# A change to a kernel

A Trainium2 kernel in Tile for eight cores. Each change is traced through the code before it is run; then its result is given, and at the end why.

## The inputs

From the reference program:

~~~python
kernel_name = 'mk_adj_preln_d4_adj_r2_dc1f47'
~~~

The reference program's inputs, by name, type and shape, before any split over the cores:

~~~text
x: bfloat16 [16, 512, 256]
adj: bfloat16 [16, 512, 512]
L0_gnn_W1: bfloat16 [512, 256]
L0_gnn_b1: bfloat16 [512]
L0_gnn_gamma: bfloat16 [512]
L0_gnn_beta: bfloat16 [512]
L0_gnn_W2: bfloat16 [256, 512]
L0_gnn_b2: bfloat16 [256]
L1_gnn_Wv: bfloat16 [256, 256]
L1_gnn_bv: bfloat16 [256]
L1_gnn_aw: bfloat16 [512, 1]
L1_gnn_ab: bfloat16 [1]
L1_gnn_Wk: bfloat16 [3, 256, 256]
L1_gnn_bk: bfloat16 [3, 256]
L2_gnn_Wp: bfloat16 [8, 256, 32]
L2_gnn_bp: bfloat16 [8, 32]
L2_gnn_C: bfloat16 [8, 32, 32]
L3_gnn_kernel: bfloat16 [256, 256]
~~~

## The kernel

This version passes the check below. Parts that the changes do not touch are left out, as marked.

~~~python
import concourse.bass as bass
from concourse import mybir
from concourse.masks import make_identity
ALU = mybir.AluOpType
AF = mybir.ActivationFunctionType
F32 = mybir.dt.float32
BF = mybir.dt.bfloat16
P = 128
N = 512
D = 256
NT = 4
EPS = 1e-5
# ... lines 13 to 45 stand in the diff
            nc.sync.dma_start(out=A[:, 2 * h : 2 * h + 2, :], in_=av[:, 2 * h : 2 * h + 2, :])
        nc.sync.dma_start(out=xb[:], in_=xv)
        return xb, A
    def load_weights(self):
        nc, wp, ins = self.nc, self.wp, self.ins
        w = {}
        def ld(name, shape, src, eng=None):
            t = wp.tile(shape, BF, name=name)
            (eng or nc.sync).dma_start(out=t[:], in_=src)
# ... lines 55 to 66 left out
        bkp = wp.tile([P, D], BF, name="bk")
# ... lines 68 to 71 left out
    def load_weights2(self, w):
        nc, wp, ins = self.nc, self.wp, self.ins
# ... lines 74 to 77 left out
        t = wp.tile([P, 2, 8, 32], BF, name="Wp")
# ... lines 79 to 84 left out
        bpp = wp.tile([P, D], BF, name="bprow")
# ... lines 86 to 88 left out
        bd = wp.tile([P, 2, P], BF, name="bd")
# ... lines 90 to 95 left out
    def consts(self, w):
        nc, wp = self.nc, self.wp
        idb = wp.tile([P, P], BF, name="idb")
        make_identity(nc, idb[:])
        ones = wp.tile([P, P], BF, name="ones")
        nc.gpsimd.memset(ones[:], 1.0)
        self.wsrc = wp.tile([P, 512], BF, name="wsrc")
        nc.vector.memset(self.wsrc[:], 0.0)
        self.zeros = wp.tile([P, D], BF, name="zeros")
        nc.gpsimd.memset(self.zeros[:], 0.0)
        nhalf = wp.tile([P, 4], F32, name="nhalf")
        nc.gpsimd.memset(nhalf[:], -0.5)
# ... lines 108 to 114 stand in the diff
        pt = self.mmT()
        for db in range(2):
            for fb in range(4):
                T.transpose(
                    pt[:, db * 512 + fb * P : db * 512 + fb * P + P],
                    w["W1"][:, fb, db * P : db * P + P],
                    self.idb[:],
                )
        S.copy(W1T[:].rearrange("p a b -> p (a b)"), pt[:])
# ... lines 124 to 130 stand in the diff
        G.tensor_copy(betf[:], w["bet"][:])
        inv = wp.tile([P, P], BF, name="invF")
        G.memset(inv[:], 1.0 / 512.0)
        betb = wp.tile([P, 4, P], BF, name="betb")
        for fb in range(4):
            G.tensor_scalar(betb[:, fb, :], self.ones[:], betf[:, fb : fb + 1], None, ALU.mult)
        W2T = wp.tile([P, 4, D], BF, name="W2T")
        W2g = wp.tile([P, 4, D], BF, name="W2g")
        pt = self.mmT()
# ... lines 140 to 149 left out
        pm = self.mm()
# ... lines 151 to 155 left out
        S.copy(mb[:], pm[:])
        W2c = wp.tile([P, 4, D], BF, name="W2c")
        for fb in range(4):
            G.tensor_tensor(W2c[:, fb, :], W2g[:, fb, :], mb[:, 0:D], ALU.subtract)
# ... lines 160 to 166 stand in the diff
            for db in range(2):
                T.transpose(
                    pt[:, kb * D + db * P : kb * D + db * P + P], w["Wv"][:, db, kb * P : kb * P + P], self.idb[:]
                )
        S.copy(WvT[:].rearrange("p a b -> p (a b)"), pt[:, 0 : 2 * D])
        bvf = wp.tile([P, 2], F32, name="bvf")
        G.tensor_copy(bvf[:], w["bv"][:])
# ... lines 174 to 176 left out
        pm = self.mm()
# ... lines 178 to 188 left out
        G.tensor_copy(abf[:], w["ab"][:])
        c0 = wp.tile([P, 1], F32, name="c0")
        G.tensor_tensor(c0[:], wa[:, 4:5], abf[:], ALU.add)
        waj = wp.tile([P, 2], BF, name="waj")
        G.tensor_copy(waj[:], wa[:, 0:4].rearrange("p (d j) -> p d j", j=2)[:, :, 0])
        wai = wp.tile([P, 2, P], BF, name="wai")
        for db in range(2):
            G.tensor_scalar(wai[:, db, :], self.ones[:], wa[:, 2 * db + 1 : 2 * db + 2], None, ALU.mult)
# ... lines 197 to 203 stand in the diff
        WpT = wp.tile([P, 2, D], BF, name="WpT")
        pt = self.mmT()
        for kb in range(2):
            for db in range(2):
                T.transpose(pt[:, kb * D + db * P : kb * D + db * P + P], Wp[:, db, kb * P : kb * P + P], self.idb[:])
        S.copy(WpT[:].rearrange("p a b -> p (a b)"), pt[:, 0 : 2 * D])
        pm = self.mm()
        for db in range(2):
            for kb in range(2):
                T.matmul(
                    pm[:, db * D + kb * P : db * D + kb * P + P], WpT[:, kb, db * P : db * P + P], w["bd"][:, kb, :],
                    start=True, stop=True,
                )
        WC = wp.tile([P, 2, D], BF, name="WC")
        S.copy(WC[:].rearrange("p a b -> p (a b)"), pm[:])
        pb = self.mm()
        for kb in range(2):
            T.matmul(pb[:, kb : kb + 1], w["bd"][:, kb, :], w["bp"][:, kb : kb + 1], start=True, stop=True)
        bcf = wp.tile([P, 2], F32, name="bcf")
        S.copy(bcf[:], pb[:, 0:2])
# ... lines 224 to 239 stand in the diff
                V.bn_aggr(mv[:, t, :], st[:, t, :])
            V.tensor_scalar(ve[:], mv[:, :, 1], EPS, None, ALU.add)
# ... lines 242 to 251 stand in the diff
            V.tensor_tensor(m2[:], mt[:], mt[:], ALU.mult)
            V.scalar_tensor_tensor(ve[:], ss[:], 1.0 / D, m2[:], ALU.mult, ALU.subtract)
            V.tensor_scalar(ve[:], ve[:], 0.0, EPS, ALU.max, ALU.add)
            G.tensor_tensor(rs[:], ve[:], self.nhalf[:], ALU.pow)
            mean = mt[:]
# ... lines 257 to 263 stand in the diff
                S.activation(
                    h[:, t, :], xin[:, t, :], AF.Relu, bias=nm[:, t : t + 1], scale=rs[:, t : t + 1], accum_out=acc
                )
            elif want_sum:
                V.scalar_tensor_tensor(h[:, t, :], cx[:, t, :], rs[:, t : t + 1], self.zeros[:], ALU.mult, ALU.max, accum_out=acc)
            else:
                V.tensor_scalar(h[:, t, :], cx[:, t, :], rs[:, t : t + 1], None, ALU.mult)
# ... lines 271 to 301 stand in the diff
            )
        pts = [self.mmT() for _ in range(2)]
        for e2 in range(2):
            pt = pts[e2]
            for c in range(NT):
                for k in range(2):
                    et = 2 * e2 + k
# ... lines 309 to 325 stand in the diff
        for c in range(NT):
            for et in range(NT):
                T.matmul(pd[:, c : c + 1], HT[:, et, c * P : c * P + P], AT[:, et, 0:1], start=et == 0, stop=et == 3)
# ... lines 329 to 361 stand in the diff
                T.matmul(pm[:], w["W1T"][:, db, fb * P : fb * P + P], gT[:, db, :], start=db == 0, stop=db == 1)
            if fb % 2 == 0:
                S.activation(r[:, fb, :], pm[:], AF.Relu, bias=w["b1f"][:, fb : fb + 1])
            else:
                V.tensor_scalar(r[:, fb, :], pm[:], w["b1f"][:, fb : fb + 1], 0.0, ALU.add, ALU.max)
        for fb in (0, 1, 2, 3):
            if fb % 2 == 0:
# ... lines 369 to 375 stand in the diff
                T.matmul(pst[:, c : c + 1], r[:, fb, c * P : c * P + P], self.ones[:, 0:1], start=fb == 0, stop=fb == 3)
# ... lines 377 to 392 stand in the diff
                c = 2 * c2 + k
                for fb in range(4):
                    T.matmul(pm[:, k * D : k * D + D], r[:, fb, c * P : c * P + P], w["W2c"][:, fb, :], start=fb == 0, stop=fb == 3)
# ... lines 396 to 404 stand in the diff
                c = 2 * c2 + k
                for ct in range(NT):
                    T.matmul(pm[:, k * D : k * D + D], K[:, ct, c * P : c * P + P], y[:, ct, :], start=ct == 0, stop=ct == 3)
            for k in range(2):
                c = 2 * c2 + k
                V.scalar_tensor_tensor(
                    x1[:, c, :], pm[:, k * D : k * D + D], dn[:, c : c + 1], xh[:, c, :], ALU.mult, ALU.add,
                    accum_out=sm[:, c : c + 1],
                )
# ... lines 414 to 448 stand in the diff
                for k in range(2):
                    t = 2 * t2 + k
                    o = pm[:, k * D : k * D + D]
                    if kk == 0:
                        T.matmul(o, self.ones[:], w["bk"][:, :], start=True, stop=False)
# ... lines 454 to 469 stand in the diff
                t = 2 * t2 + k
                for jt in range(NT):
                    T.matmul(pm[:, k * D : k * D + D], al[:, jt, t * P : t * P + P], z2[:, jt, :], start=jt == 0, stop=jt == 3)
# ... lines 473 to 481 stand in the diff
                t = 2 * t2 + k
                for jt in range(NT):
                    T.matmul(pm[:, k * D : k * D + D], al[:, jt, t * P : t * P + P], y1[:, jt, :], start=jt == 0, stop=jt == 3)
            for k in range(2):
                t = 2 * t2 + k
                V.scalar_tensor_tensor(xw0[:, t, :], pm[:, k * D : k * D + D], ri[:, t : t + 1], xw0[:, t, :], ALU.mult, ALU.add)
                V.scalar_tensor_tensor(
                    x2[:, t, :], xw0[:, t, :], 0.0, x1[:, t, :], ALU.max, ALU.add, accum_out=sm[:, t : t + 1]
                )
# ... lines 491 to 505 stand in the diff
                T.matmul(pm[:], Wp[:, db, kb * P : kb * P + P], hT[:, db, :], start=db == 0, stop=db == 1)
            S.activation(XpT[:, kb, :], pm[:], AF.Identity, bias=w["bpf"][:, kb : kb + 1])
            pd = self.mm()
# ... lines 509 to 515 stand in the diff
                t = 2 * t2 + k
                o = pm[:, k * D : k * D + D]
                T.matmul(o, self.ones[:], w["bprow"][:, :], start=True, stop=False)
# ... lines 519 to 533 stand in the diff
                        T.matmul(ps[:, k, :], XdT[qs, hg, mt * P : mt * P + P], XpT[qs, hg, :], start=True, stop=True, tile_position=(32 * q, 0))
                    prs = pr[:, 2 * pair : 2 * pair + 2, :]
                    V.tensor_tensor(prs, ps[:], AT[:, mt, :].unsqueeze(1).to_broadcast([P, 2, N]), ALU.mult)
                S.activation(th[:], pr[:], AF.Tanh)
# ... lines 538 to 548 stand in the diff
        for t in range(NT):
            V.scalar_tensor_tensor(
                x3[:, t, :], pt[:, t * D : t * D + D], 1.0, x2[:, t, :], ALU.mult, ALU.add, accum_out=sm[:, t : t + 1]
            )
# ... lines 553 to 572 stand in the diff
                t = 2 * t2 + k
                for fb in range(2):
                    T.matmul(pm[:, k * D : k * D + D], tT[:, fb, t * P : t * P + P], w["Kn"][:, fb, :], start=fb == 0, stop=fb == 1)
            for k in range(2):
                t = 2 * t2 + k
                S.activation(rl[:, t, :], pm[:, k * D : k * D + D], AF.Relu, scale=mk[:, t : t + 1])
                V.tensor_tensor(ob[:, t, :], rl[:, t, :], x3[:, t, :], ALU.add)
        return ob
    def ship(self, s, ob, nch):
        tc, nc = self.tc, self.nc
        ov = self.out.rearrange("(r s) (t p) d -> s p r t d", s=2, p=P)
        nb = NT // nch
        evc = [self.sp.tile([P, 8, nb, D], BF, name=f"ev{s}_{c}", tag=f"ev_{c}") for c in range(nch)]
        with tc.collective(replica_groups=[list(range(8))], shared_outs=[e[:] for e in evc], sems=nch) as cc:
            for c in range(nch):
                cc.remote_dma_broadcast_einops(
                    evc[c][:].rearrange("p r t d -> p r (t d)"),
                    ob[:, c * nb : (c + 1) * nb, :].rearrange("p t d -> p (t d)"),
                    remote_sem=cc.sems[c], repeat="R p f -> S p R f",
                )
            for c in range(nch):
                cc.wait_inc(cc.sems[c], 16, acquire=[evc[c][:]])
                for r in range(8):
                    nc.sync.dma_start(out=ov[s, :, r, c * nb : (c + 1) * nb], in_=evc[c][:, r])
def kernel(tc, ins, outs):
    nc = tc.nc
    PS = bass.MemoryType.PSUM
# ... lines 600 to 659 stand in the diff
~~~

## The check

Each version is built for the chip and then run in the instruction-level simulator with its race detector on. The run must end, and the outputs must be finite and agree with the reference within bounds. A version can fail by a data race, a semaphore race, a deadlock, NaN or inf, wrong values, a read of memory that it has not written, or a refusal by the build. The simulator fills memory that was never written with NaN and refuses most reads of bytes that still belong to an earlier tile. Tile gives a tile its slot at its first write; tiles of one tag take their slots in the order in which the code first writes them, while other ready work may be reordered; a deadlock over slots is found when the kernel is built. The race detector takes semaphore waits and drains, with what follows from them, as order. Queue order serves between TensorE's matmuls and transposes, except in the row-tile case below; on another engine it does not order a compute instruction's write after an earlier compute instruction's read, whatever the distance. It also counts as data races, when nothing orders them, two engines on one PSUM bank and 32-partition quadrant, reads included; two matmuls from different row tiles of one tiling mode into one bank and quadrant; and two Pool instructions in which different Q7 cores both read or both write the same 16 partitions, the cores being counted from each operand's start partition. A wait on an engine's compute instruction covers its earlier compute instructions. Most reads of SBUF or PSUM bytes last written under another tensor's name are refused, padding included.

## Change 1, to the kernel above

~~~diff
--- before.py
+++ after.py
@@ -13,33 +13,291 @@
 LEAD = ("core_a", "core_b", "hbm")
 def input_shard_spec():
     return {"x": (LEAD, None, None), "adj": (LEAD, None, None)}
+class _Lazy:
+    def __init__(self, h, chain=()):
+        self.h, self.chain = h, chain
+    def __getitem__(self, key):
+        return _Lazy(self.h, self.chain + (("get", key, None),))
+    def __getattr__(self, name):
+        return lambda *a, **k: _Lazy(self.h, self.chain + ((name, a, k),))
+    def on(self, ap):
+        for name, a, k in self.chain:
+            ap = ap[a] if name == "get" else getattr(ap, name)(*a, **k)
+        return ap
+class _Bank:
+    def __init__(self, wide, dt):
+        self.wide, self.dt = wide, dt
+        self.ops, self.where = [], None
+    def view(self, tiles, where):
+        t = tiles[where[0]]
+        if self.wide:
+            return t[:]
+        ap = t[:, where[1], :]
+        return ap if self.dt == F32 else ap.bitcast(self.dt)
+class _Op:
+    __slots__ = (
+        "eng", "fn", "args", "kw", "cost", "preds", "succs", "bank", "prio", "idx", "nleft", "ready", "end",
+        "start", "samp", "hook", "alloc",
+    )
+class _Eng:
+    def __init__(self, rec, eng, real):
+        self.rec, self.eng, self.real = rec, eng, real
+    def __getattr__(self, name):
+        return lambda *a, **k: self.rec.add(self.eng, getattr(self.real, name), name, a, k)
+class _Rec:
+    LAT = {"T": 190, "V": 190, "S": 190, "G": 130}
+    slack = 0
+    SELF = {"T": 0, "V": 60, "S": 60, "G": 70}
+    def __init__(self, tiles, arrive):
+        self.tiles, self.arrive = tiles, arrive
+        self.ops, self.w, self.r = [], {}, {}
+        self.samp = 0
+        self.banks = []
+    def bank(self, wide=False, dt=F32):
+        b = _Bank(wide, dt)
+        self.banks.append(b)
+        return _Lazy(b)
+    def region(self, ap):
+        if isinstance(ap, _Lazy):
+            b = ap.h
+            v = ap.on(b.view(self.tiles, (0, 0)))
+            key, base = id(b), b.view(self.tiles, (0, 0)).offset
+        else:
+            v, key, base = ap, ap.name, 0
+        esz = 2 if v.dtype == BF else 4
+        dims = list(v.ap)
+        row = dims[0][0]
+        off = (v.offset - (base if isinstance(ap, _Lazy) and row else 0)) % row if row else v.offset
+        ext = 1 + sum((n - 1) * abs(st) for st, n in dims[1:])
+        nel = 1
+        for st, n in dims[1:]:
+            nel *= n
+        return key, off * esz, (off + ext) * esz, nel, v
+    def add(self, eng, fn, name, a, k):
+        o = _Op()
+        o.eng, o.fn, o.args, o.kw = eng, fn, a, k
+        o.samp, o.idx, o.hook, o.alloc = self.samp, len(self.ops), None, False
+        outs, ins = [], []
+        for i, v in enumerate(a):
+            if hasattr(v, "rearrange") or isinstance(v, _Lazy):
+                (outs if i == 0 else ins).append(v)
+        for n, v in k.items():
+            if v is not None and (hasattr(v, "rearrange") or isinstance(v, _Lazy)):
+                (outs if n in ("out", "accum_out") else ins).append(v)
+        preds = {}
+        o.ready = 0
+        R = [self.region(v) for v in ins]
+        W = [self.region(v) for v in outs]
+        for key, lo, hi, _, _ in R:
+            hit = False
+            for l2, h2, p in self.w.get(key, ()):
+                if l2 < hi and lo < h2:
+                    preds[p.idx] = p
+                    hit = True
+            if not hit and key in self.arrive:
+                o.ready = max(o.ready, self.arrive[key](lo))
+        for key, lo, hi, _, _ in W:
+            for l2, h2, p in self.w.get(key, ()):
+                if l2 < hi and lo < h2:
+                    preds[p.idx] = p
+            for l2, h2, p in self.r.get(key, ()):
+                if l2 < hi and lo < h2:
+                    preds[p.idx] = p
+        for key, lo, hi, _, _ in R:
+            self.r.setdefault(key, []).append((lo, hi, o))
+        for key, lo, hi, _, _ in W:
+            lst = self.w.setdefault(key, [])
+            lst[:] = [e for e in lst if not (lo <= e[0] and e[1] <= hi)]
+            lst.append((lo, hi, o))
+            rl = self.r.get(key)
+            if rl:
+                rl[:] = [e for e in rl if not (lo <= e[0] and e[1] <= hi and e[2] is not o)]
+        if eng == "T" and isinstance(a[0], _Lazy) and "tile_position" not in k:
+            for p in reversed(a[0].h.ops):
+                if p.eng == "T":
+                    preds[p.idx] = p
+                    break
+        o.preds = [p for p in preds.values() if p is not o]
+        o.succs = []
+        for p in o.preds:
+            p.succs.append(o)
+        o.bank = []
+        for v in outs + ins:
+            if isinstance(v, _Lazy):
+                if not v.h.ops:
+                    o.alloc = True
+                if not v.h.ops or v.h.ops[-1] is not o:
+                    v.h.ops.append(o)
+                o.bank.append(v.h)
+        o.cost = self.cost(eng, name, a, k, R, W, ins, outs)
+        self.ops.append(o)
+        return o
+    def cost(self, eng, name, a, k, R, W, ins, outs):
+        n = W[0][3]
+        if eng == "T":
+            if n == 1 and name == "matmul":
+                return 26
+            if "tile_position" in k:
+                return 125
+            return int(n * 0.49) + 1
+        lz = any(isinstance(v, _Lazy) for v in ins)
+        nin = R[0][3] if R else n
+        ptr = sum(1 for r in R[1:] if r[3] == 1 and nin > 1)
+        n = max(n, nin)
+        b16 = all(r[4].dtype == BF for r in R if r[3] > 1) and W[0][4].dtype == BF
+        if eng == "V":
+            if n <= 16:
+                return 73
+            if name == "bn_stats":
+                return 335
+            if name == "bn_aggr":
+                return 75
+            if name == "scalar_tensor_tensor":
+                return int(65 + n / 0.96 + (60 if lz and ptr else 0))
+            if name == "tensor_tensor":
+                return int(65 + n / (1.92 if b16 and not lz else 0.96))
+            if lz:
+                return int(65 + n / (1.92 if R[0][4].dtype == BF else 0.96) + 60 * ptr)
+            return int(65 + n / (3.84 if b16 else 1.92) + 60 * min(ptr, 1))
+        if eng == "S":
+            c = n * 0.833 + (52 if lz else 94) + 93 * ptr
+            if k.get("accum_out") is not None:
+                c += 93
+            return int(c)
+        if k and False or (len(a) > 3 and a[3] == ALU.pow):
+            return 983
+        if n <= 16:
+            return 150
+        if name == "tensor_scalar":
+            return 450 + n
+        return int(120 + n * 1.96)
+    def order(self, bias):
+        for o in reversed(self.ops):
+            o.prio = o.cost + max((s.prio0 if False else s.prio + (self.LAT[o.eng] if s.eng != o.eng else self.SELF[o.eng]) for s in o.succs), default=0)
+        key = {o.idx: o.prio + bias[o.samp] for o in self.ops}
+        avail = {e: 9200 for e in "TVSG"}
+        cand = {e: [] for e in "TVSG"}
+        for o in self.ops:
+            o.nleft = len(o.preds)
+            if not o.nleft:
+                cand[o.eng].append(o)
+        free = {(p, q): 0 for p in range(len(self.tiles)) for q in range(2)}
+        left = {id(b): len(b.ops) for b in self.banks}
+        done = []
+        def place(b):
+            if b.wide:
+                ok = [p for p in range(len(self.tiles) - 1, -1, -1) if (p, 0) in free and (p, 1) in free]
+                if not ok:
+                    return None
+                p = min(ok, key=lambda p: max(free[(p, 0)], free[(p, 1)]))
+                return (p, 0), max(free[(p, 0)], free[(p, 1)])
+            if not free:
+                return None
+            ok = sorted(free, key=lambda w: (free[w] if free[w] > now[0] else 0, (w[0], 1 - w[1]) in free, w))
+            return ok[0], free[ok[0]]
+        now = [0]
+        total = len(self.ops)
+        while len(done) < total:
+            best = None
+            for e in "TVSG":
+                for o in cand[e]:
+                    t = max(avail[e], o.ready)
+                    if o.alloc:
+                        now[0] = t
+                        where = None
+                        for b in o.bank:
+                            if b.where is None:
+                                where = place(b)
+                        if where is None:
+                            continue
+                        t = max(t, where[1])
+                    kk = (t, -key[o.idx])
+                    if best is None or t < best[0]:
+                        best = (t, e)
+            assert best is not None, "no free bank"
+            t0, e = best
+            pick = None
+            for o in cand[e]:
+                t = max(avail[e], o.ready)
+                w = None
+                if o.alloc:
+                    now[0] = t
+                    for b in o.bank:
+                        if b.where is None:
+                            w = place(b)
+                            break
+                    if w is None:
+                        continue
+                    t = max(t, w[1])
+                if t <= t0 + self.slack and (pick is None or key[o.idx] > key[pick[0].idx]):
+                    pick = (o, t, w)
+            o, t, w = pick
+            cand[e].remove(o)
+            if o.alloc:
+                for b in o.bank:
+                    if b.where is None:
+                        b.where = w[0]
+                        if b.wide:
+                            del free[(w[0][0], 0)], free[(w[0][0], 1)]
+                        else:
+                            del free[w[0]]
+            o.start, o.end = t, t + o.cost
+            avail[e] = o.end
+            done.append(o)
+            for b in o.bank:
+                left[id(b)] -= 1 if True else 0
+            for b in set(o.bank):
+                if all(x.nleft == -1 or x is o for x in b.ops):
+                    lat = 190 if o.eng != "T" else 0
+                    for q in (0, 1) if b.wide else (b.where[1],):
+                        free[(b.where[0], q)] = max(x.end for x in b.ops) + lat
+            o.nleft = -1
+            for s in o.succs:
+                s.nleft -= 1
+                s.ready = max(s.ready, o.end + (self.LAT[o.eng] if s.eng != o.eng else self.SELF[o.eng]))
+                if s.nleft == 0:
+                    cand[s.eng].append(s)
+        self.sim_end = max(o.end for o in done)
+        return done
+    def emit(self, done):
+        fix = lambda v: v.on(v.h.view(self.tiles, v.h.where)) if isinstance(v, _Lazy) else v
+        for o in done:
+            o.fn(*[fix(v) for v in o.args], **{n: fix(v) for n, v in o.kw.items()})
+            if o.hook:
+                o.hook()
 class _Kern:
-    def __init__(self, tc, ins, out, wp, sp, big, psm, psa):
+    def __init__(self, tc, ins, out, wp, sp, tiles):
         self.tc, self.nc, self.ins, self.out = tc, tc.nc, ins, out
-        self.wp, self.sp, self.big = wp, sp, big
-        self.psm, self.psa = psm, psa
-        self.cur = 0
-        self.wide = True
-        self.rr = [0, 0]
-    def spin(self, t, n):
-        for _ in range(n):
-            self.nc.tensor.matmul(t[:, 0:512], self.wsrc[:, 0:P], self.wsrc[:], start=True, stop=True)
-    def bank(self):
-        c = self.cur
-        self.rr[c] += 1
-        return self.wide and self.rr[c] % 3 == 0
-    def mm(self, name="mm"):
-        if self.bank():
-            return self.psa[self.cur].tile([P, 512], F32, name=name, tag="ps")
-        return self.psm[self.cur].tile([P, 512], F32, name=name, tag="mm")
-    def mmT(self, name="mmT"):
-        if self.bank():
-            return self.psa[self.cur].tile([P, 1024], BF, name=name, tag="ps")
-        return self.psm[self.cur].tile([P, 1024], BF, name=name, tag="mm")
+        self.wp, self.sp = wp, sp
+        nc = tc.nc
+        self.store = {}
+        self.rec = _Rec(tiles, {})
+        self.T, self.V = _Eng(self.rec, "T", nc.tensor), _Eng(self.rec, "V", nc.vector)
+        self.S, self.G = _Eng(self.rec, "S", nc.scalar), _Eng(self.rec, "G", nc.gpsimd)
+    def buf(self, shape, dt, name=None, tag=None):
+        tag = tag or name
+        n = 1
+        for d in shape[1:]:
+            n *= d
+        nb = n * (2 if dt == BF else 4)
+        if tag not in self.store:
+            self.store[tag] = (self.sp.tile([P, nb // 4 if nb % 4 == 0 else nb], F32 if nb % 4 == 0 else BF, name=tag), nb)
+        t, have = self.store[tag]
+        assert have == nb, tag
+        ap = t[:]
+        if dt != F32:
+            ap = ap.bitcast(dt)
+        if len(shape) == 3:
+            ap = ap.rearrange("p (a b) -> p a b", b=shape[2])
+        return ap
+    def mm(self, wide=False):
+        return self.rec.bank(wide)
+    def mmT(self):
+        return self.rec.bank(False, BF)
     def load_sample(self, s):
         nc, sp = self.nc, self.sp
-        xb = sp.tile([P, NT, D], BF, name=f"xb{s}")
-        A = sp.tile([P, NT, N], BF, name=f"A{s}")
+        xb = self.buf([P, NT, D], BF, name=f"xb{s}")
+        A = self.buf([P, NT, N], BF, name=f"A{s}")
         xv = self.ins["x"][s].rearrange("(t p) d -> p t d", p=P)
         av = self.ins["adj"][s].rearrange("(t p) e -> p t e", p=P)
         for h in range(2):
@@ -108,7 +366,7 @@
         self.idb, self.ones, self.nhalf = idb, ones, nhalf
     def prep_L0a(self, w):
         nc, wp = self.nc, self.wp
-        T, V, S, G = nc.tensor, nc.vector, nc.scalar, nc.gpsimd
+        T, V, S, G = self.T, self.V, self.S, self.G
         b1f = wp.tile([P, 4], F32, name="b1f")
         G.tensor_copy(b1f[:], w["b1"][:])
         W1T = wp.tile([P, 2, 512], BF, name="W1T")
@@ -124,7 +382,7 @@
         w.update(b1f=b1f, W1T=W1T)
     def prep_L0b(self, w):
         nc, wp = self.nc, self.wp
-        T, V, S, G = nc.tensor, nc.vector, nc.scalar, nc.gpsimd
+        T, V, S, G = self.T, self.V, self.S, self.G
         gf = wp.tile([P, 4], F32, name="gf")
         G.tensor_copy(gf[:], w["gam"][:])
         betf = wp.tile([P, 4], F32, name="betf")
@@ -160,7 +418,7 @@
         w.update(W2c=W2c, bw=mb)
     def prep_L1(self, w):
         nc, wp = self.nc, self.wp
-        T, V, S, G = nc.tensor, nc.vector, nc.scalar, nc.gpsimd
+        T, V, S, G = self.T, self.V, self.S, self.G
         WvT = wp.tile([P, 2, D], BF, name="WvT")
         pt = self.mmT()
         for kb in range(2):
@@ -197,7 +455,7 @@
         w.update(c0=c0, waj=waj, wai=wai)
     def prep_L2(self, w):
         nc, wp = self.nc, self.wp
-        T, V, S, G = nc.tensor, nc.vector, nc.scalar, nc.gpsimd
+        T, V, S, G = self.T, self.V, self.S, self.G
         bpf = wp.tile([P, 2], F32, name="bpf")
         G.tensor_copy(bpf[:], w["bp"][:])
         Wp = w["Wp"][:].rearrange("p t h k -> p t (h k)")
@@ -224,16 +482,16 @@
         w.update(bpf=bpf, bcf=bcf, WC=WC)
     def ln_relu(self, s, l, xin, sm=None, want_sum=False):
         nc, sp = self.nc, self.sp
-        V, S, G = nc.vector, nc.scalar, nc.gpsimd
-        ve = sp.tile([P, NT], F32, name=f"ve{l}_{s}")
-        rs = sp.tile([P, NT], F32, name=f"rs{l}_{s}")
-        nm = sp.tile([P, NT], F32, name=f"nm{l}_{s}")
-        h = sp.tile([P, NT, D], BF, name=f"h{l}_{s}", tag=f"h{l%2}_{s}")
-        cx = sp.tile([P, NT, D], BF, name=f"cx{l}_{s}", tag=f"cx_{s}")
+        V, S, G = self.V, self.S, self.G
+        ve = self.buf([P, NT], F32, name=f"ve{l}_{s}")
+        rs = self.buf([P, NT], F32, name=f"rs{l}_{s}")
+        nm = self.buf([P, NT], F32, name=f"nm{l}_{s}")
+        h = self.buf([P, NT, D], BF, name=f"h{l}_{s}", tag=f"h{l%2}_{s}")
+        cx = self.buf([P, NT, D], BF, name=f"cx{l}_{s}", tag=f"cx_{s}")
         dv = (0, 1)
         if sm is None:
-            st = sp.tile([P, NT, 6], F32, name=f"st{l}_{s}")
-            mv = sp.tile([P, NT, 2], F32, name=f"mv{l}_{s}")
+            st = self.buf([P, NT, 6], F32, name=f"st{l}_{s}")
+            mv = self.buf([P, NT, 2], F32, name=f"mv{l}_{s}")
             for t in range(NT):
                 V.bn_stats(st[:, t, :], xin[:, t, :])
             for t in range(NT):
@@ -242,10 +500,10 @@
             G.tensor_tensor(rs[:], ve[:], self.nhalf[:], ALU.pow)
             mean = mv[:, :, 0]
         else:
-            ss = sp.tile([P, NT], F32, name=f"ss{l}_{s}")
-            sq = sp.tile([P, NT, D], BF, name=f"sq{l}_{s}", tag=f"sq_{s}")
-            mt = sp.tile([P, NT], F32, name=f"mt{l}_{s}")
-            m2 = sp.tile([P, NT], F32, name=f"m2{l}_{s}")
+            ss = self.buf([P, NT], F32, name=f"ss{l}_{s}")
+            sq = self.buf([P, NT, D], BF, name=f"sq{l}_{s}", tag=f"sq_{s}")
+            mt = self.buf([P, NT], F32, name=f"mt{l}_{s}")
+            m2 = self.buf([P, NT], F32, name=f"m2{l}_{s}")
             for t in range(NT):
                 S.activation(sq[:, t, :], xin[:, t, :], AF.Square, accum_out=ss[:, t : t + 1])
             V.tensor_scalar(mt[:], sm[:], 1.0 / D, None, ALU.mult)
@@ -257,7 +515,7 @@
         for t in dv:
             V.tensor_scalar(cx[:, t, :], xin[:, t, :], mean[:, t : t + 1], 0.0, ALU.subtract, ALU.max)
         V.scalar_tensor_tensor(nm[:], mean, -1.0, rs[:], ALU.mult, ALU.mult)
-        hs = sp.tile([P, NT], F32, name=f"hs{l}_{s}") if want_sum else None
+        hs = self.buf([P, NT], F32, name=f"hs{l}_{s}") if want_sum else None
         for t in range(NT):
             acc = hs[:, t : t + 1] if want_sum else None
             if t not in dv:
@@ -271,31 +529,31 @@
         return h, hs
     def transpose_h(self, s, l, h):
         nc, sp = self.nc, self.sp
-        hT = sp.tile([P, 2, N], BF, name=f"hT{l}_{s}", tag=f"hT_{s}")
+        hT = self.buf([P, 2, N], BF, name=f"hT{l}_{s}", tag=f"hT_{s}")
         pt = self.mmT()
         for db in range(2):
             for t in range(NT):
-                nc.tensor.transpose(
+                self.T.transpose(
                     pt[:, db * N + t * P : db * N + t * P + P], h[:, t, db * P : db * P + P], self.idb[:]
                 )
-        nc.vector.tensor_copy(hT[:].rearrange("p a b -> p (a b)"), pt[:])
+        self.V.tensor_copy(hT[:].rearrange("p a b -> p (a b)"), pt[:])
         return hT
     def bcast_cols(self, s, name, col):
         nc, sp = self.nc, self.sp
-        dg = sp.tile([P, NT, P], BF, name=f"dg{name}_{s}")
+        dg = self.buf([P, NT, P], BF, name=f"dg{name}_{s}")
         for t in range(NT):
-            nc.vector.tensor_scalar(dg[:, t, :], self.idb[:], col[:, t : t + 1], None, ALU.mult)
+            self.V.tensor_scalar(dg[:, t, :], self.idb[:], col[:, t : t + 1], None, ALU.mult)
         pm = self.mm()
-        nc.tensor.matmul(pm[:], self.ones[:], dg[:].rearrange("p a b -> p (a b)"), start=True, stop=True)
-        r = sp.tile([P, N], BF, name=f"bc{name}_{s}")
-        nc.vector.tensor_copy(r[:], pm[:])
+        self.T.matmul(pm[:], self.ones[:], dg[:].rearrange("p a b -> p (a b)"), start=True, stop=True)
+        r = self.buf([P, N], BF, name=f"bc{name}_{s}")
+        self.V.tensor_copy(r[:], pm[:])
         return r
     def graph_prep(self, s, A):
         nc, sp = self.nc, self.sp
-        T, V, S, G = nc.tensor, nc.vector, nc.scalar, nc.gpsimd
-        AT = sp.tile([P, NT, N], BF, name=f"AT{s}")
-        HT = sp.tile([P, NT, N], BF, name=f"HT{s}", tag=f"u3{s}")
-        H = sp.tile([P, NT, N], BF, name=f"H{s}", tag=f"u1{s}")
+        T, V, S, G = self.T, self.V, self.S, self.G
+        AT = self.buf([P, NT, N], BF, name=f"AT{s}")
+        HT = self.buf([P, NT, N], BF, name=f"HT{s}", tag=f"u3{s}")
+        H = self.buf([P, NT, N], BF, name=f"H{s}", tag=f"u1{s}")
         for c2 in range(2):
             V.tensor_scalar(
                 H[:, 2 * c2 : 2 * c2 + 2, :], A[:, 2 * c2 : 2 * c2 + 2, :], 0.0, None, ALU.not_equal
@@ -309,17 +567,16 @@
                     T.transpose(pt[:, k * N + c * P : k * N + c * P + P], A[:, c, et * P : et * P + P], self.idb[:])
             V.tensor_scalar(HT[:, 2 * e2 : 2 * e2 + 2, :].rearrange("p a b -> p (a b)"), pt[:], 0.0, None, ALU.not_equal)
             S.copy(AT[:, 2 * e2 : 2 * e2 + 2, :].rearrange("p a b -> p (a b)"), pt[:])
-        yield
         pb = self.mm()
         for et in range(NT):
             for c in range(NT):
                 T.matmul(pb[:, et : et + 1], H[:, c, et * P : et * P + P], self.ones[:, 0:1], start=c == 0, stop=c == 3)
-        be = sp.tile([P, NT], F32, name=f"be{s}")
-        dn = sp.tile([P, NT], F32, name=f"dn{s}")
-        dm = sp.tile([P, NT], F32, name=f"dm{s}")
+        be = self.buf([P, NT], F32, name=f"be{s}")
+        dn = self.buf([P, NT], F32, name=f"dn{s}")
+        dm = self.buf([P, NT], F32, name=f"dm{s}")
         V.tensor_scalar(be[:], pb[:, 0:4], 1.0, None, ALU.max)
         V.reciprocal(be[:], be[:])
-        HTB = sp.tile([P, NT, N], BF, name=f"HTB{s}", tag=f"u2{s}")
+        HTB = self.buf([P, NT, N], BF, name=f"HTB{s}", tag=f"u2{s}")
         for et in range(NT):
             V.tensor_scalar(HTB[:, et, :], HT[:, et, :], be[:, et : et + 1], None, ALU.mult)
         pd = self.mm()
@@ -329,33 +586,29 @@
         V.tensor_scalar(dm[:], pd[:, 0:4], 2e-38, None, ALU.max)
         V.reciprocal(dm[:], dm[:])
         V.scalar_tensor_tensor(dn[:], pd[:, 0:4], 0.0, dm[:], ALU.is_gt, ALU.mult)
-        yield
-        K = sp.tile([P, NT, N], BF, name=f"K{s}")
+        K = self.buf([P, NT, N], BF, name=f"K{s}", tag=f"K{s}")
         for cb in range(NT):
             pm = self.mm()
             for et in range(NT):
                 T.matmul(pm[:], HTB[:, et, cb * P : cb * P + P], HT[:, et, :], start=et == 0, stop=et == 3)
             S.copy(K[:, cb, :], pm[:])
-        yield
         dnb = self.bcast_cols(s, "dn", dn)
         return AT, K, dn, dnb
     def layer0(self, s, w, xb, h0, K, dn, dnb):
         nc, sp = self.nc, self.sp
-        T, V, S, G = nc.tensor, nc.vector, nc.scalar, nc.gpsimd
-        xh = sp.tile([P, NT, D], F32, name=f"xh{s}", tag=f"u4{s}")
+        T, V, S, G = self.T, self.V, self.S, self.G
+        xh = self.buf([P, NT, D], F32, name=f"xh{s}", tag=f"u4{s}")
         for c in range(NT):
             G.tensor_tensor(xh[:, c, :], xb[:, c, :], h0[:, c, :], ALU.add)
             G.tensor_tensor(xh[:, c, :], xh[:, c, :], w["b2"][:], ALU.add)
-        yield
-        gT = sp.tile([P, 2, N], BF, name=f"gT{s}", tag=f"v1{s}")
+        gT = self.buf([P, 2, N], BF, name=f"gT{s}", tag=f"v1{s}")
         for db in range(2):
             pm = self.mm()
             for ct in range(NT):
                 T.matmul(pm[:], h0[:, ct, db * P : db * P + P], K[:, ct, :], start=ct == 0, stop=ct == 3)
             V.tensor_tensor(gT[:, db, :], pm[:], dnb[:], ALU.mult)
-        yield
-        r = sp.tile([P, 4, N], BF, name=f"r{s}", tag=f"u1{s}")
-        r2 = sp.tile([P, 4, N], BF, name=f"r2{s}", tag=f"u2{s}")
+        r = self.buf([P, 4, N], BF, name=f"r{s}", tag=f"u1{s}")
+        r2 = self.buf([P, 4, N], BF, name=f"r2{s}", tag=f"u2{s}")
         for fb in range(4):
             pm = self.mm()
             for db in range(2):
@@ -369,7 +622,6 @@
                 V.tensor_tensor(r2[:, fb, :], r[:, fb, :], r[:, fb, :], ALU.mult)
             else:
                 S.activation(r2[:, fb, :], r[:, fb, :], AF.Square)
-        yield
         pst = self.mm()
         for c in range(NT):
             for fb in range(4):
@@ -377,16 +629,15 @@
         for c in range(NT):
             for fb in range(4):
                 T.matmul(pst[:, 4 + c : 5 + c], r2[:, fb, c * P : c * P + P], self.ones[:, 0:1], start=fb == 0, stop=fb == 3)
-        ms = sp.tile([P, 8], F32, name=f"ms{s}")
-        va = sp.tile([P, NT], F32, name=f"va{s}")
-        rs = sp.tile([P, NT], F32, name=f"rsq{s}")
+        ms = self.buf([P, 8], F32, name=f"ms{s}")
+        va = self.buf([P, NT], F32, name=f"va{s}")
+        rs = self.buf([P, NT], F32, name=f"rsq{s}")
         V.tensor_scalar(ms[:], pst[:, 0:8], 1.0 / 512.0, None, ALU.mult)
         V.tensor_tensor(va[:], ms[:, 0:4], ms[:, 0:4], ALU.mult)
         V.tensor_tensor(va[:], ms[:, 4:8], va[:], ALU.subtract)
         V.tensor_scalar(va[:], va[:], 0.0, EPS, ALU.max, ALU.add)
         G.tensor_tensor(rs[:], va[:], self.nhalf[:], ALU.pow)
-        yield
-        y = sp.tile([P, NT, D], BF, name=f"y{s}", tag=f"v2{s}")
+        y = self.buf([P, NT, D], BF, name=f"y{s}", tag=f"v2{s}")
         for c2 in range(2):
             pm = self.mm()
             for k in range(2):
@@ -396,9 +647,8 @@
             for k in range(2):
                 c = 2 * c2 + k
                 V.scalar_tensor_tensor(y[:, c, :], pm[:, k * D : k * D + D], rs[:, c : c + 1], w["bw"][:, D : 2 * D], ALU.mult, ALU.add)
-        yield
-        x1 = sp.tile([P, NT, D], F32, name=f"x1{s}", tag=f"u5{s}")
-        sm = sp.tile([P, NT], F32, name=f"sm1{s}")
+        x1 = self.buf([P, NT, D], F32, name=f"x1{s}", tag=f"u5{s}")
+        sm = self.buf([P, NT], F32, name=f"sm1{s}")
         for c2 in range(2):
             pm = self.mm()
             for k in range(2):
@@ -414,35 +664,32 @@
         return x1, sm
     def layer1(self, s, w, x1, sm1, AT):
         nc, sp = self.nc, self.sp
-        T, V, S, G = nc.tensor, nc.vector, nc.scalar, nc.gpsimd
+        T, V, S, G = self.T, self.V, self.S, self.G
         h, _ = self.ln_relu(s, 1, x1, sm1)
-        yield
         hT = self.transpose_h(s, 1, h)
         Wk = w["Wk"]
-        yield
         psi = self.mm()
         for db in range(2):
             T.matmul(psi[:], w["wai"][:, db, :], hT[:, db, :], start=db == 0, stop=db == 1)
-        sis = sp.tile([P, N], F32, name=f"sis{s}")
+        sis = self.buf([P, N], F32, name=f"sis{s}")
         S.mul(sis[:], psi[:], 0.2)
         psj = self.mm()
         for t in range(NT):
             for db in range(2):
                 T.matmul(psj[:, t : t + 1], hT[:, db, t * P : t * P + P], w["waj"][:, db : db + 1], start=db == 0, stop=db == 1)
-        sj = sp.tile([P, 2, NT], F32, name=f"sj{s}")
+        sj = self.buf([P, 2, NT], F32, name=f"sj{s}")
         V.tensor_scalar(sj[:, 0, :], psj[:, 0:4], w["c0"][:, 0:1], 0.8, ALU.add, ALU.mult)
         V.tensor_scalar(sj[:, 1, :], psj[:, 0:4], w["c0"][:, 0:1], 0.2, ALU.add, ALU.mult)
-        yield
-        ex = sp.tile([P, NT, N], BF, name=f"ex{s}", tag=f"u1{s}")
-        al = sp.tile([P, NT, N], BF, name=f"al{s}", tag=f"u2{s}")
+        ex = self.buf([P, NT, N], BF, name=f"ex{s}", tag=f"u1{s}")
+        al = self.buf([P, NT, N], BF, name=f"al{s}", tag=f"u2{s}")
         for jt in range(NT):
-            zz = sp.tile([P, N], F32, name=f"zz{s}", tag=f"zz{s}{jt % 2}")
+            zz = self.buf([P, N], F32, name=f"zz{s}", tag=f"zz{jt}{s}")
             V.scalar_tensor_tensor(zz[:], psi[:], sj[:, 0, jt : jt + 1], sis[:], ALU.add, ALU.max)
             S.activation(ex[:, jt, :], zz[:], AF.Exp, bias=sj[:, 1, jt : jt + 1])
             V.tensor_tensor(al[:, jt, :], ex[:, jt, :], AT[:, jt, :], ALU.mult)
-        z2 = sp.tile([P, NT, D], BF, name=f"z2{s}", tag=f"v2{s}")
-        xw1 = sp.tile([P, NT, D], F32, name=f"xw1{s}", tag=f"u3{s}")
-        xw0 = sp.tile([P, NT, D], F32, name=f"xw0{s}", tag=f"u4{s}")
+        z2 = self.buf([P, NT, D], BF, name=f"z2{s}", tag=f"v2{s}")
+        xw1 = self.buf([P, NT, D], F32, name=f"xw1{s}", tag=f"u3{s}")
+        xw0 = self.buf([P, NT, D], F32, name=f"xw0{s}", tag=f"u4{s}")
         for kk, dst in ((2, z2), (1, xw1), (0, xw0)):
             for t2 in range(2):
                 pm = self.mm()
@@ -454,16 +701,14 @@
                     for db in range(2):
                         T.matmul(o, hT[:, db, t * P : t * P + P], Wk[:, kk, db, :], start=db == 0 and kk != 0, stop=db == 1)
                 S.copy(dst[:, 2 * t2 : 2 * t2 + 2, :].rearrange("p a b -> p (a b)"), pm[:])
-            if kk != 1:
-                yield
         pss = self.mm()
         for i in range(NT):
             for jt in range(NT):
                 T.matmul(pss[:, i : i + 1], al[:, jt, i * P : i * P + P], self.ones[:, 0:1], start=jt == 0, stop=jt == 3)
-        ri = sp.tile([P, NT], F32, name=f"ri{s}")
+        ri = self.buf([P, NT], F32, name=f"ri{s}")
         V.tensor_scalar(ri[:], pss[:, 0:4], 1e-12, None, ALU.add)
         V.reciprocal(ri[:], ri[:])
-        y1 = sp.tile([P, NT, D], BF, name=f"y1{s}")
+        y1 = self.buf([P, NT, D], BF, name=f"y1{s}")
         for t2 in range(2):
             pm = self.mm()
             for k in range(2):
@@ -473,9 +718,8 @@
             for k in range(2):
                 t = 2 * t2 + k
                 V.scalar_tensor_tensor(y1[:, t, :], pm[:, k * D : k * D + D], ri[:, t : t + 1], xw1[:, t, :], ALU.mult, ALU.add)
-        yield
-        x2 = sp.tile([P, NT, D], F32, name=f"x2{s}")
-        sm = sp.tile([P, NT], F32, name=f"sm2{s}")
+        x2 = self.buf([P, NT, D], F32, name=f"x2{s}")
+        sm = self.buf([P, NT], F32, name=f"sm2{s}")
         for t2 in range(2):
             pm = self.mm()
             for k in range(2):
@@ -491,15 +735,13 @@
         return x2, sm
     def layer2(self, s, w, x2, sm2, AT):
         nc, sp = self.nc, self.sp
-        T, V, S, G = nc.tensor, nc.vector, nc.scalar, nc.gpsimd
+        T, V, S, G = self.T, self.V, self.S, self.G
         h, _ = self.ln_relu(s, 2, x2, sm2)
-        yield
         hT = self.transpose_h(s, 2, h)
         Wp = w["Wp"][:].rearrange("p t h k -> p t (h k)")
-        yield
-        XpT = sp.tile([P, 2, N], BF, name=f"XpT{s}")
-        XdT = sp.tile([P, 2, N], BF, name=f"XdT{s}")
-        Xp = sp.tile([P, NT, D], BF, name=f"Xp{s}", tag=f"v2{s}")
+        XpT = self.buf([P, 2, N], BF, name=f"XpT{s}")
+        XdT = self.buf([P, 2, N], BF, name=f"XdT{s}")
+        Xp = self.buf([P, NT, D], BF, name=f"Xp{s}", tag=f"v2{s}")
         for kb in range(2):
             pm = self.mm()
             for db in range(2):
@@ -509,7 +751,6 @@
             for db in range(2):
                 T.matmul(pd[:], w["WC"][:, db, kb * P : kb * P + P], hT[:, db, :], start=db == 0, stop=db == 1)
             V.tensor_scalar(XdT[:, kb, :], pd[:], w["bcf"][:, kb : kb + 1], None, ALU.add)
-        yield
         for t2 in range(2):
             pm = self.mm()
             for k in range(2):
@@ -519,15 +760,14 @@
                 for db in range(2):
                     T.matmul(o, hT[:, db, t * P : t * P + P], Wp[:, db, :], start=False, stop=db == 1)
             S.copy(Xp[:, 2 * t2 : 2 * t2 + 2, :].rearrange("p a b -> p (a b)"), pm[:])
-        yield "L2"
-        oT = sp.tile([P, 2, N], BF, name=f"oT{s}", tag=f"v1{s}")
+        oT = self.buf([P, 2, N], BF, name=f"oT{s}", tag=f"v1{s}")
         for hg in range(2):
-            acc = self.psm[s].tile([P, 512], F32, name="acc", tag="mm")
+            acc = self.mm()
             for mt in range(NT):
-                pr = self.big.tile([P, 4, N], BF, name="pr", tag="pr")
-                th = self.big.tile([P, 4, N], BF, name="th", tag="th")
+                pr = self.buf([P, 4, N], BF, name="pr", tag=("A", "K")[mt % 2] + str(s))
+                th = self.buf([P, 4, N], BF, name="th", tag=("u1", "u2")[mt % 2] + str(s))
                 for pair in range(2):
-                    ps = self.psa[pair].tile([P, 2, N], F32, name="ps", tag="ps")
+                    ps = self.mm(wide=True)
                     for k in range(2):
                         q = 2 * pair + k
                         qs = slice(32 * q, 32 * q + 32)
@@ -538,11 +778,10 @@
                 for q in range(4):
                     hh = hg * P + 32 * q
                     T.matmul(acc[32 * q : 32 * q + 32, :], Xp[:, mt, hh : hh + 32], th[:, q, :], start=mt == 0, stop=mt == 3, tile_position=(0, 32 * q))
-                yield
             S.activation(oT[:, hg, :], acc[:], AF.Relu)
-        pt = self.psm[s].tile([P, 1024], BF, name="mmT", tag="mm")
-        x3 = sp.tile([P, NT, D], F32, name=f"x3{s}", tag=f"u5{s}")
-        sm = sp.tile([P, NT], F32, name=f"sm3{s}")
+        pt = self.mmT()
+        x3 = self.buf([P, NT, D], F32, name=f"x3{s}", tag=f"u5{s}")
+        sm = self.buf([P, NT], F32, name=f"sm3{s}")
         for t in range(NT):
             for hg in range(2):
                 T.transpose(pt[:, t * D + hg * P : t * D + hg * P + P], oT[:, hg, t * P : t * P + P], self.idb[:])
@@ -553,20 +792,18 @@
         return x3, sm
     def layer3(self, s, w, x3, sm3, AT):
         nc, sp = self.nc, self.sp
-        T, V, S, G = nc.tensor, nc.vector, nc.scalar, nc.gpsimd
+        T, V, S, G = self.T, self.V, self.S, self.G
         h, hs = self.ln_relu(s, 3, x3, sm3, want_sum=True)
-        yield
-        mk = sp.tile([P, NT], F32, name=f"mk{s}")
+        mk = self.buf([P, NT], F32, name=f"mk{s}")
         V.tensor_scalar(mk[:], hs[:], 0.0, None, ALU.is_gt)
-        tT = sp.tile([P, 2, N], BF, name=f"tT{s}", tag=f"v1{s}")
+        tT = self.buf([P, 2, N], BF, name=f"tT{s}", tag=f"v1{s}")
         for fb in range(2):
             pm = self.mm()
             for mt in range(NT):
                 T.matmul(pm[:], h[:, mt, fb * P : fb * P + P], AT[:, mt, :], start=mt == 0, stop=mt == 3)
             S.copy(tT[:, fb, :], pm[:])
-        yield
-        ob = sp.tile([P, NT, D], BF, name=f"ob{s}")
-        rl = sp.tile([P, NT, D], F32, name=f"rl{s}", tag=f"u4{s}")
+        ob = self.buf([P, NT, D], BF, name=f"ob{s}")
+        rl = self.buf([P, NT, D], F32, name=f"rl{s}", tag=f"u4{s}")
         for t2 in range(2):
             pm = self.mm()
             for k in range(2):
@@ -600,60 +837,58 @@
     with (
         tc.tile_pool(name="wp", bufs=1) as wp,
         tc.tile_pool(name="sp", bufs=1) as sp,
-        tc.tile_pool(name="big", bufs=2) as big,
-        tc.tile_pool(name="psm0", bufs=2, space=PS) as psm0,
-        tc.tile_pool(name="psm1", bufs=2, space=PS) as psm1,
-        tc.tile_pool(name="psa0", bufs=1, space=PS) as psa0,
-        tc.tile_pool(name="psa1", bufs=1, space=PS) as psa1,
+        tc.tile_pool(name="psm", bufs=1, space=PS) as psm,
     ):
         ins = {n: v[:] for n, v in ins.items()}
-        k = _Kern(tc, ins, outs[0][:], wp, sp, big, (psm0, psm1), (psa0, psa1))
+        tiles = [psm.tile([P, 2, 512], F32, name=f"bank{i}") for i in range(4)]
+        k = _Kern(tc, ins, outs[0][:], wp, sp, tiles)
         nc.scalar.preload_act_table(AF.Tanh)
         w = {}
         k.consts(w)
         data = [None, None]
         data[0] = k.load_sample(0)
+        data[1] = k.load_sample(1)
         w = k.load_weights()
-        data[1] = k.load_sample(1)
         k.load_weights2(w)
-        def chain(s):
+        spin = tiles[3][:, 1, :]
+        for _ in range(9):
+            nc.tensor.matmul(spin, k.wsrc[:, 0:P], k.wsrc[:], start=True, stop=True)
+        times = dict(
+            W1=16100, W2=16900, b1=17100, gam=17350, bet=17600, b2=17800, Wk=19000, Wv=19400, aw=19600, bv=19800,
+            ab=19900, bk=20000, Wp=21000, bp=21200, bprow=21200, bd=22200, Kn=22600,
+        )
+        arr = {w[n].name if hasattr(w[n], "name") else w[n][:].name: (lambda lo, t=t: t) for n, t in times.items()}
+        for s in range(2):
             xb, A = data[s]
-            g = k.graph_prep(s, A)
-            next(g)
-            yield
-            next(g)
-            if s == 0:
-                k.prep_L0a(w)
+            arr[A.name] = lambda lo, s=s: 11400 + 2400 * s + (800 if lo >= 2048 else 0)
+            arr[xb.name] = lambda lo, s=s: 13000 + 2350 * s
+        k.rec.arrive.update(arr)
+        k.rec.samp = 0
+        k.prep_L0a(w)
+        k.prep_L0b(w)
+        k.prep_L1(w)
+        k.prep_L2(w)
+        for s in range(2):
+            k.rec.samp = s
+            xb, A = data[s]
+            AT, K, dn, dnb = k.graph_prep(s, A)
             h0, _ = k.ln_relu(s, 0, xb)
-            yield
-            AT, K, dn, dnb = yield from g
-            if s == 0:
-                k.prep_L0b(w)
-            yield
-            x1, sm1 = yield from k.layer0(s, w, xb, h0, K, dn, dnb)
-            if s == 0:
-                k.prep_L1(w)
-            yield
-            x2, sm2 = yield from k.layer1(s, w, x1, sm1, AT)
-            if s == 0:
-                k.prep_L2(w)
-            yield
-            x3, sm3 = yield from k.layer2(s, w, x2, sm2, AT)
-            yield "L3"
-            ob = yield from k.layer3(s, w, x3, sm3, AT)
-            yield
-            k.ship(s, ob, 2)
-        gens = [chain(0), chain(1)]
-        def step(s):
-            k.cur = s
-            got = next(gens[s], "end")
-            if got == "L2":
-                k.wide = False
-            return got
-        for _ in range(8):
-            step(0)
-        done = [False, False]
-        while not all(done):
-            for s in range(2):
-                if not done[s]:
-                    done[s] = step(s) == "end"
+            x1, sm1 = k.layer0(s, w, xb, h0, K, dn, dnb)
+            x2, sm2 = k.layer1(s, w, x1, sm1, AT)
+            x3, sm3 = k.layer2(s, w, x2, sm2, AT)
+            ob = k.layer3(s, w, x3, sm3, AT)
+            k.rec.ops[-1].hook = ("ship", s, ob)
+        done = k.rec.order((3000, 0))
+        lastop = {}
+        for o in done:
+            lastop[o.samp] = o
+        obs = {}
+        for o in done:
+            if o.hook:
+                obs[o.hook[1]] = o.hook[2]
+                o.hook = None
+        for s in range(2):
+            lastop[s].hook = lambda s=s: k.ship(s, obs[s], 2)
+        ET = mybir.EngineType
+        with tc.manual_schedule(engines={ET.PE, ET.Activation, ET.DVE}):
+            k.rec.emit(done)
~~~

### Trace

**Step 1. Hunks in diff order.**
- New `_Lazy`, `_Bank`, `_Op`, `_Eng`, `_Rec`: compute calls are recorded, list-scheduled by a cost model, given PSUM places, then emitted.
- `_Kern`: `mm`/`mmT` return a recorded bank, `mm(wide=True)` a two-bank one; `buf` keeps one SBUF tile per tag and bitcasts it.
- `prep_*`, `ln_relu`, `transpose_h`, `bcast_cols`, `graph_prep`, `layer0` to `layer3`: engines become recorders; outside `prep_*`, yields go and tiles become `buf`.
- `layer1`: `zz` tags go from two to four per sample.
- `layer2`: `pr` shares tags A and K, `th` shares u1 and u2, `acc` and `ps` come from the common banks.
- `kernel`: four PSUM tiles `[P, 2, 512]` F32, a spin, arrival times, `order((3000, 0))`, and `emit` under `manual_schedule` for PE, Activation and DVE.

**Step 2. Shared SBUF tags.** Do the byte sizes meet `assert have == nb, tag`? u1: H, r, ex and th are 4·512·2 = 4096 bytes. u2: HTB, r2, al and th are 4096. u3: HT 4096, xw1 4·256·4 = 4096. u4 and u5 hold F32 `[NT, D]`, 4096. v1 and v2 are 2048. A and K are 4096, as is `pr`. Every size agrees. All uses of one tag are views of one tile, so no reader meets another tensor's name. `region` keys them on `ap.name`, so `pr` in A0 waits in the recorded order for the transposes that read A0.

**Step 3. PSUM space.** Four tiles of 2·512·4 = 4096 bytes fill 8 banks of 2 KiB exactly. A narrow bank is `t[:, where[1], :]`, one bank; the bf16 bitcast gives 1024 columns. The spin writes `tiles[3][:, 1, :]`, a legal matmul output that nothing reads.

**Step 4. Accumulation groups in a narrow bank.** Could the reordering interleave two `start=True` groups of `pst`? The line `for p in reversed(a[0].h.ops)` makes each TensorE instruction without `tile_position` a successor of the previous one on its bank. Groups stay in recorded order. For `acc`, `tile_position` skips that line, but `region` reduces the offset modulo the row, so all four quadrants occupy bytes 0 to 2048 and each matmul follows its predecessor through `self.w`. These places hold.

**Step 5. The wide bank's two matmuls.** In `layer2`, `ps = self.mm(wide=True)` receives `T.matmul(ps[:, k, :], ..., tile_position=(32 * q, 0))` for k = 0 and 1. Is k = 1 ordered after k = 0? The regions are bytes 0 to 2048 and 2048 to 4096, so `l2 < hi and lo < h2` fails. The TensorE chain is skipped because `tile_position` is in `k`. XdT and XpT are only read. No edge joins them.

Which of the two requests the place? `if not v.h.ops: o.alloc = True` marks only the first recorded, k = 0. For k = 1 `alloc` is False.

**Step 6. The scheduler on k = 1.** Suppose k = 0 cannot be placed now. In `order`, k = 0 either meets `continue` or gets a `t` raised to the bank's free time. For k = 1, `if o.alloc` is skipped and `t = max(avail[e], o.ready)`. Its priority equals that of k = 0 (same cost, same successor), so k = 0 wins only while placeable at that time. Otherwise k = 1 is picked with `b.where` still None. Nothing asserts on this; `emit` finds a place later because k = 0 has been placed by the end of `order`.

**Step 7. A run of hg = 0.** When XpT and XdT for hg = 0 are ready, 16 score matmuls (mt 0 to 3, pair 0 and 1, k 0 and 1) are candidates together; nothing else holds them back. Each costs 125. The consumer `V.tensor_tensor(prs, ps[:], ...)` costs about 65 + 1024/0.96 = 1131, and its bank frees 190 later. With four free tiles, the first 8 matmuls take about 1000 units, while the first multiply starts near 440 and the second near 1570. The fifth pair's k = 0 must wait for a bank. The k = 1 matmuls of pairs five to eight have no such limit, so TensorE takes them at about 1000, 1125, 1250 and 1375 when it has nothing of higher priority.

Pair six later receives the tile of pair two, whose multiply starts near 1570. Its k = 1 matmul was emitted near 1125, before that multiply. Emission order is program order for Tile, so the multiply reads pair six's half in place of pair two's. That is a definite overwrite of live data. Other-sample work could shift the times, but each multiply occupies VectorE nine times as long as one matmul does TensorE.

**Step 8. Does the overwrite also leave accesses unordered?** The two k = 1 matmuls write the same `(p, 1)` bank with no VectorE read emitted between them, so no wait through VectorE joins them. k = 1 uses q = 1 for pair 0 and q = 3 for pair 1: row tiles 32 and 96. The Trainium skill's PSUM page says different row tiles may not access one PSUM bank at once and leaves the synchronisation to software. Queue order is not enough across row tiles of one tiling mode in one bank and quadrant.

Do the parities differ? With four tiles cycling strictly, pair two and pair six both use q = 3. But `acc` takes one narrow bank, which breaks one tile for wide use, and the other sample's narrow banks take halves too. With three wide tiles in rotation, pair n and pair n+3 have opposite parity, so row tile 32 meets row tile 96 in one bank, over all quadrants. hg = 1 adds eight more early k = 1 matmuls. A mixed case is therefore very probable.

**Step 9. Remaining places.** `zz` with four tags per sample only removes reuse. `ship` runs as a hook on each sample's last operation, after every write of `ob` has been emitted. The lines for `K`, `dn` and the layer-3 relu keep their operands, and no engine gains an illegal memory. `times` names keys of `w` partly set in left-out lines; nothing printed contradicts them.

**Step 10. Weighing.** The missing edge between the two halves of a wide bank lets a matmul run before its bank is reserved. Wrong values would follow from an overwrite like that of step 7, but they show only when outputs are compared. The unordered row-tile writes into one bank come up during the run itself, as soon as a reuse changes pair parity. The forecast is a data race in PSUM, with wrong values as the alternative.

Verdict before the run: it fails with a data race (chance of passing: 21 in 100).

### Result

The version failed with a data race.

~~~text
concourse.bass_interp.WorkerRaceCondition: Worker process crashed during simulation: 1 (exit code 1), 2 (exit code 1), 3 (exit code 1), 4 (exit code 1), 5 (exit code 1), 6 (exit code 1), 7 (exit code 1), 8 (exit code 1)
Worker 1 raised bass_rust.PsumBankConflict: PSUM bank conflict (core 0): PE WRITE(bank3_106) and the earlier PE WRITE(bank3_106) both use PSUM bank 7, partitions 0-31, and nothing orders them: the earlier instruction is PE instruction #1116 and engine PE is only synchronized with PE instructions through #1108. PSUM collision: two Tensor Engine matmuls from different row tiles (stationary operands at SBUF partitions 32 and 96, tiling mode 32x128) write the same PSUM bank quadrant (partitions 0-127 and 0-127) without ordering. The PE array runs different row tiles of one tiling mode concurrently [cut]
Prior Instruction I-1192 :  PE Matmult wait:S[Activation_88]>=78 out=[dt.float32@bank3_106_set+512:[[1024, 128], [1, 512]]] in=[dt.bfloat16@XpT0_253_set+32768:[[1024, 32], [1, 512]], dt.bfloat16@XdT0_254_set+32768:[[1024, 32], [1, 128]]] start_tensor_calc=True stop_tensor_calc=True tile_size=(32, 128) tile_position=(32, 0) ldweights=False  layer=timed_kernel
Current Instruction I-1194 :  PE Matmult out=[dt.float32@bank3_106_set+512:[[1024, 128], [1, 512]]] in=[dt.bfloat16@XpT0_253_set+98304:[[1024, 32], [1, 512]], dt.bfloat16@XdT0_254_set+98304:[[1024, 32], [1, 128]]] start_tensor_calc=True stop_tensor_calc=True tile_size=(32, 128) tile_position=(96, 0) ldweights=False  layer=timed_kernel
Prior Instruction Traceback:
File "kernel.py", line 894, in kernel
k.rec.emit(done)
File "kernel.py", line 265, in emit
o.fn(*[fix(v) for v in o.args], **{n: fix(v) for n, v in o.kw.items()})
~~~

## Trying a fix

Steps 5, 6 and 8 found it. I-1192 (PE #1116, row tile 32) and I-1194 (row tile 96) are `k` = 1 matmuls in bank 7, half 1 of `bank3_106`, unordered. Chaining tiled matmuls too keeps every `k` = 1 behind the placement of its bank.

~~~diff
--- before.py
+++ after.py
@@ -113,5 +113,5 @@
             if rl:
                 rl[:] = [e for e in rl if not (lo <= e[0] and e[1] <= hi and e[2] is not o)]
-        if eng == "T" and isinstance(a[0], _Lazy) and "tile_position" not in k:
+        if eng == "T" and isinstance(a[0], _Lazy):
             for p in reversed(a[0].h.ops):
                 if p.eng == "T":
~~~

Each `k` = 1 matmul becomes a candidate only after `k` = 0 has placed the wide bank, so the multiply that read the bank's previous use precedes it and orders both row tiles. The `acc` matmuls were already chained. Priorities before the scores rise slightly, so a changed schedule could meet `no free bank`, or a fault after the scores could show; both look less likely than a pass. Chance of passing: 77 in 100.

The patched version passed the check.

The pass confirms the cause and the patch cures it: `k` = 1 can no longer be issued before its bank has a place (not run on a chip). The edge exists only in the recorder and adds no wait of its own; it gives up issuing `k` = 1 ahead of `k` = 0. `order` still asserts nothing about `b.where` at issue, a place worth guarding. The predicted rise in priorities met no `no free bank`.

## Why change 1 failed

The rule is stated by the message and by the PSUM page of the Trainium skill: different row tiles of one tiling mode may not write one bank and quadrant unordered. A chip is harmed: that page measured error 1004 at four or more fp32 columns, and these matmuls write 512. The old kernel gave each `pair` its own `self.psa[pair]` slot, with Tile's release between tenants.

The trace in hindsight. The forecast of a data race was right. Steps 5 and 6 decided it, and they hold. Step 7 calls definite an overwrite that rests on four tiles assumed free; its times, and step 8's rotation of three tiles with `acc` holding a half, were guesses.

The result settles that opposite parities meet in one bank, for sample 0 and hg = 0. The offsets of XdT give mt = 0 for both matmuls, so the first two pairs met. Fewer than two wide places were free for them in time, so neither four free tiles nor a meeting of pair n with pair n+3 is what happened there.

An overwrite of live scores follows from the reported pair, since the second matmul rewrites the half before any reader of the first one's scores. Step 7's own pairs two and six are not shown, and no run shows wrong values. The patched version lacks that fault too, since its k = 1 cannot precede k = 0.

To carry over. When a list scheduler assigns buffers while it orders, check that every user of a buffer has an edge from the operation that allocates it, above all users of disjoint parts. For tiled matmuls, check also which row tiles can meet in one PSUM bank without a wait.
